# A change to a kernel

A Trainium2 kernel in raw Bass. Each change is traced through the code before it is run; then its result is given, and at the end why.

## The inputs

From the reference program:

~~~python
kernel_name = 'mk_decoder_preln_d2_seqx_r8_a7f19c'
~~~

The reference program's inputs, by name, type and shape:

~~~text
x: float32 [16, 128, 128]
ctx_1024: float32 [16, 77, 128]
mask_BxS2_bf1: bool [16, 77]
mask_BxS2_ik0: int32 [16, 77]
L0_attn_t_k: float32 [128, 128]
L0_attn_t_v: float32 [128, 128]
L0_attn_t_q: float32 [128, 128]
L0_attn_W1: float32 [32, 128]
L0_attn_b1: float32 [32]
L0_attn_W2: float32 [128, 32]
L0_attn_b2: float32 [128]
L0_xattn_Wq: float32 [128, 128]
L0_xattn_Wk: float32 [128, 128]
L0_xattn_Wv: float32 [128, 128]
L0_xattn_Wo: float32 [128, 128]
L0_xattn_bo: float32 [128]
L0_xattn_g1: float32 [128]
L0_xattn_b1: float32 [128]
L0_xattn_g2: float32 [128]
L0_xattn_b2: float32 [128]
L0_ffn_W_router: float32 [128, 8]
L0_ffn_b_router: float32 [8]
L0_ffn_W1: float32 [8, 128, 512]
L0_ffn_b1: float32 [8, 512]
L0_ffn_W2: float32 [8, 512, 128]
L0_ffn_b2: float32 [8, 128]
L1_attn_Wq: float32 [128, 128]
L1_attn_Wk: float32 [64, 128]
L1_attn_Wv: float32 [64, 128]
L1_attn_Wo: float32 [128, 128]
L1_attn_bo: float32 [128]
L1_xattn_Wq: float32 [128, 128]
L1_xattn_bq: float32 [128]
L1_xattn_Wk: float32 [128, 128]
L1_xattn_bk: float32 [128]
L1_xattn_Wv: float32 [128, 128]
L1_xattn_bv: float32 [128]
L1_ffn_gate_w: float32 [8, 128]
L1_ffn_w1: float32 [8, 512, 128]
L1_ffn_b1: float32 [8, 512]
L1_ffn_w2: float32 [8, 128, 512]
L1_ffn_b2: float32 [8, 128]
~~~

## The kernel

This version passes the check below. Parts that the changes do not touch are left out, as marked.

~~~python
import concourse.bass as bass
from concourse import mybir
from contextlib import ExitStack, contextmanager
F32 = mybir.dt.float32
F32R = mybir.dt.float32r
BF16 = mybir.dt.bfloat16
I32 = mybir.dt.int32
U8 = mybir.dt.uint8
ALU = mybir.AluOpType
ACT = mybir.ActivationFunctionType
AX = mybir.AxisListType
NB = 16
P = 128
TC = 77
NH = 16
# ... lines 16 to 21 stand in the diff
FF = 512
FC = FF // P
EPS = 1e-5
# ... lines 25 to 32 left out
ROWS = ["x0_o", "s1_o", "x1_v", "s_b2"]
def wait(eng, sem, value):
    if isinstance(value, int) and value <= 0:
        return
    eng.wait_ge(sem, value)
def pass_waits(eng, m):
    eng.sem_inc(m["passed"], 1)
class Steps:
    def __init__(self, eng, sem, b, per):
        self.eng, self.sem, self.base, self.per, self.n = eng, sem, b * per, per, 0
    def done(self, ins):
        self.n += 1
        assert self.n <= self.per
        ins.then_inc(self.sem, 1)
        self.eng.wait_ge(self.sem, self.base + self.n)
    def end(self):
        assert self.n == self.per, (self.n, self.per)
def staggered(eng, stages, first=6):
    lags = [lag for lag, _ in stages]
    last = NB + min(min(lags), 0) // 2 * 2
    def peeled(k):
        for lag, stage in stages:
            if 0 <= k - lag < NB:
                stage(k - lag, (k - lag) % 2)
    for k in range(min(lags), first):
        peeled(k)
    with eng.Fori(0, (last - first) // 2) as i:
        for u in range(2):
            for lag, stage in stages:
                stage(i * 2 + (first + u - lag), (first + u - lag) % 2)
    for k in range(last, NB + max(lags)):
        peeled(k)
def build(nc, t, out):
    ctx = ExitStack()
    with ctx:
        def sb(name, shape, dt=F32):
            return ctx.enter_context(nc.sbuf_tensor(name, shape, dt))
        def sem(name):
            return ctx.enter_context(nc.semaphore(name))
# ... lines 72 to 75 left out
        rows = sb("rows", [1, len(ROWS), P])
# ... lines 77 to 80 left out
        headsel = sb("headsel", [P, 3, HG])
        alibi = sb("alibi", [P, NH, P], BF16)
        m = dict(x=x, sq=sq, half=half, cols=cols, rows=rows, ones=ones, ones_bf=ones_bf,
                 ident_bf=ident_bf, half_power=half_power, headsel=headsel, alibi=alibi)
# ... lines 85 to 95 stand in the diff
        for q in (0, 1):
            m[f"b1_{q}"] = sb(f"b1_{q}", [P, NE, FC])
            m[f"b2_{q}"] = sb(f"b2_{q}", [P, NE])
# ... lines 99 to 110 left out
        masks_placed = sem("masks_placed")
        loaded_context = sem("loaded_context")
        loaded_rest = sem("loaded_rest")
        stored = sem("stored")
        m.update(masks_placed=masks_placed, loaded_scan=loaded_scan, loaded_mask=loaded_mask, loaded_context=loaded_context, loaded_rest=loaded_rest,
                 stored=stored)
# ... lines 117 to 128 left out
        m.update(w_hi=hi, w_lo=lo)
        yield
def load_and_scan(nc, t, m):
    x = m["x"]
    eye, ones = m["eye"], m["ones"]
    GS = 4
    ctx = ExitStack()
    with ctx:
        def sb(name, shape, dt=F32):
            return ctx.enter_context(nc.sbuf_tensor(name, shape, dt))
        def ps(name, c):
            return c.enter_context(nc.psum_tensor(name, [P, 512], F32))
        sems = []
        def sem(name):
            sems.append(nc.alloc_semaphore(name=name))
            return sems[-1]
        def flat(tile, g):
            return tile[:, GS * g:GS * (g + 1), :].rearrange("p b d -> p (b d)")
# ... lines 147 to 154 left out
        qT = sb("qT", [P, NB, P])
        e0T = sb("e0T", [P, NB, P])
        set_pool, set_dve = sem("scan_set_pool"), sem("scan_set_dve")
# ... lines 158 to 163 stand in the diff
        e0T_ready, e0T_sb, z_ready, z_sb = sem("s_e0T"), sem("s_e0T_sb"), sem("s_z"), sem("s_z_sb")
        q_ready, q_added = sem("s_q"), sem("s_q_added")
        c_counted, c_centred, c_rstd_ready, c_normed = (
            sem(n) for n in ("c_counted", "c_centred", "c_rstd_ready", "c_normed"))
        c_turned, cT_sb, k_ready, k_sb, v0_ready, v0_sb, v1_ready, v1_sb = (
            sem(n) for n in ("c_turned", "c_cT_sb", "c_k", "c_k_sb", "c_v0", "c_v0_sb", "c_v1", "c_v1_sb"))
        SCAN_LOADS = 6
        with ExitStack() as pctx:
            def csb(name, shape):
                return pctx.enter_context(nc.sbuf_tensor(name, shape, F32))
            c_stats, c_mv = csb("c_stats", [TC, GS, 6]), csb("c_mv", [TC, NB, 2])
            c_var, c_rstd = csb("c_var", [TC, NB]), csb("c_rstd", [TC, NB])
            xn, xnT = csb("xn", [P, NB, P]), csb("xnT", [P, NB, P])
# ... lines 177 to 182 stand in the diff
            mk_0 = pctx.enter_context(nc.sbuf_tensor("mk_0", [NB, TC], BF16))
            mk_1 = pctx.enter_context(nc.sbuf_tensor("mk_1", [NB, 3, TC], BF16))
            groups = range(NB // GS)
            def normalise_all(dve, src, rows, st, mv_, rstd_, out, s_counted, s_centred, s_rstd, s_normed, loaded):
                for g in groups:
                    if loaded is not None:
                        dve.wait_ge(loaded[g], 16)
                    wait(dve, s_centred, GS * g)
                    for j in range(GS):
                        nc.vector.bn_stats(st[:, j, :], src[:, GS * g + j, :]).then_inc(s_counted, 1)
# ... lines 193 to 203 left out
            def rstd_all(pool, rows, mv_, var_, rstd_, s_centred, s_rstd):
                for g in groups:
                    of = slice(GS * g, GS * (g + 1))
# ... lines 207 to 210 left out
            with ExitStack() as pc:
                p_x, p_zT, p_qT, p_e0T, p_z, p_q = (ps(f"p_{n}", pc) for n in ("x", "zT", "qT", "e0T", "z", "q"))
                with nc.Block() as block:
                    @block.sync
                    def _(sp):
                        def load(dst, src, s):
                            sp.dma_start(dst, src).then_inc(s, 16)
                        ls = m["loaded_scan"]
                        NS = 4
# ... lines 220 to 223 left out
                        lc = m["loaded_context"]
                        load(c[:, :, :], t["ctx"].rearrange("b p d -> p b d"), lc)
                        load(ctxT[:, :, :], t["ctxT"], lc)
# ... lines 227 to 233 stand in the diff
                        load(w2[:, :], t["scan_w2"], ls)
                        load(b1c[:, :], t["scan_b1"].rearrange("(p a) -> p a", a=1), ls)
                        load(b1r[:, :], t["scan_b1"].rearrange("(a p) -> a p", a=1), ls)
                        lm = m["loaded_mask"]
                        load(mk_u8[:, :], t["mask_0"], lm)
                        load(mk_i32[:, :], t["mask_1"], lm)
# ... lines 240 to 246 stand in the diff
                            for r in range(2):
                                rest.append((m["half"][:, j, :, :].rearrange("p (k r) d -> p k r d", r=2)[:, :, r, :],
                                             t["halves"][j].rearrange("p (k d) -> p k d", d=DH)))
# ... lines 250 to 259 left out
                    def _(pool):
                        nc.gpsimd.memset(m["half_power"][:, :], -0.5).then_inc(set_pool, 1)
                        pool.wait_ge(set_pool, 1)
                        rstd_all(pool, P, mv, var, rstd, centred, rstd_ready)
# ... lines 264 to 269 stand in the diff
                    def _(dve):
                        normalise_all(dve, x, P, stats, mv, rstd, xn, counted, centred, rstd_ready, normed, loaded_x)
                        dve.wait_ge(loaded_squares, 16)
                        nc.vector.tensor_tensor(tkv[:, :], m["w"]("tk"), m["w"]("tv"), ALU.subtract).then_inc(set_dve, 1)
                        nc.vector.tensor_copy(m["ident_bf"][:, :], eye).then_inc(set_dve, 1)
                        for g in groups:
                            dve.wait_ge(q_ready, g + 1)
                            nc.vector.tensor_tensor(flat(x, g), p_q[:, :], flat(x, g), ALU.add).then_inc(q_added, 1)
                            if g == 0:
                                dve.wait_ge(m["loaded_context"], 96)
                                normalise_all(dve, c, TC, c_stats, c_mv, c_rstd, c, c_counted, c_centred, c_rstd_ready, c_normed, None)
                    @block.scalar
                    def _(act):
                        def copy(s, done, to, bank):
                            act.wait_ge(s, g + 1)
                            nc.scalar.activation(to, bank, ACT.Copy).then_inc(done, 1)
                        for g in groups:
                            copy(turned, xnT_sb, flat(xnT, g), p_x[:, :])
                            copy(zT_ready, zT_sb, flat(zT, g), p_zT[:, :])
                            copy(qT_ready, qT_sb, flat(qT, g), p_qT[:, :])
                            copy(e0T_ready, e0T_sb, flat(e0T, g), p_e0T[:, :])
                            copy(z_ready, z_sb, flat(z, g), p_z[:, :])
                    @block.tensor
                    def _(pe):
                        mm = nc.tensor.matmul
                        pe.wait_ge(loaded_squares, 16)
                        def turn(g):
                            wait(pe, xnT_sb, g)
                            pe.wait_ge(normed, GS * (g + 1))
                            for j in range(GS):
                                last = nc.tensor.transpose(p_x[:, P * j:P * (j + 1)], xn[:, GS * g + j, :], eye)
                            last.then_inc(turned, 1)
                        turn(0)
                        for g in groups:
# ... lines 304 to 317 left out
                            for j in range(GS):
                                last = nc.tensor.transpose(p_z[:, P * j:P * (j + 1)], zT[:, GS * g + j, :], eye)
                            last.then_inc(z_ready, 1)
                            pe.wait_ge(qT_sb, g + 1)
                            wait(pe, q_added, g)
                            for j in range(GS):
                                last = nc.tensor.transpose(p_q[:, P * j:P * (j + 1)], qT[:, GS * g + j, :], eye)
                            last.then_inc(q_ready, 1)
            with ExitStack() as pc:
# ... lines 327 to 334 stand in the diff
                        sp.dma_start(m["mask_0"][0:1, :, :].rearrange("a b k -> a (b k)"), mk_0[:, :]).then_inc(m["masks_placed"], 16)
                        for r in range(3):
                            sp.dma_start(m["mask_1"][r:r + 1, :, :].rearrange("a b k -> a (b k)"), mk_1[:, r, :]).then_inc(m["masks_placed"], 16)
                    @block.tensor
                    def _(pe):
                        mm = nc.tensor.matmul
                        pe.wait_ge(m["loaded_context"], 96)
                        def turn(g):
                            wait(pe, cT_sb, g)
                            pe.wait_ge(c_normed, GS * (g + 1))
# ... lines 345 to 366 stand in the diff
                        def copy_cT(g):
# ... lines 368 to 374 stand in the diff
                            if g + 1 < len(groups):
# ... lines 376 to 390 stand in the diff
def scan(nc, m, pre, sems):
    x, eye, ones = m["x"], m["eye"], m["ones"]
    ctx = ExitStack()
    with ctx:
        def sb(name, shape, dt=F32):
            return ctx.enter_context(nc.sbuf_tensor(f"s_{name}", shape, dt))
        def sem(name):
            sems.append(nc.alloc_semaphore(name=f"t_{name}"))
            return sems[-1]
# ... lines 400 to 413 left out
        p_aT, p_aqT, p_a, p_eT, p_e, p_g1, p_g2, p_out = (
            ctx.enter_context(nc.psum_tensor(f"p_{n}", [P, 512], F32)) for n in ("aT", "aqT", "a", "eT", "e", "g1", "g2", "out"))
# ... lines 416 to 419 left out
        set_up, z_copied, zT_copied = sem("set_up"), sem("z_copied"), sem("zT_copied")
# ... lines 421 to 428 left out
        def at(tile, b):
            return tile[:, bass.ds(b, 1), :].rearrange("p a d -> p (a d)")
# ... lines 431 to 437 left out
        with nc.Block() as block:
            @block.gpsimd
            def _(pool):
# ... lines 441 to 458 left out
            def _(dve):
# ... lines 460 to 534 left out
            def _(pe):
# ... lines 536 to 591 left out
def attention(nc, m, name, T, mask, mask_rows, exp_scale, sel, experts_of=None, q=None):
    x = m["x"]
    eye, ones, ones_bf = m["eye"], m["ones"], m["ones_bf"]
    own = name == "s1"
    L = 1 if own else 0
    GW = HG * T
    ctx = ExitStack()
    with ctx:
        def sb(n, shape, dt=F32):
            return ctx.enter_context(nc.sbuf_tensor(f"{name}_{n}", shape, dt))
        def sem(n):
            return ctx.enter_context(nc.semaphore(f"{name}_{n}"))
# ... lines 604 to 606 left out
        rstd = sb("rstd", [P, 2, 1])
        xn = sb("xn", [P, 2, P])
        xT = sb("xT", [P, P])
# ... lines 610 to 623 stand in the diff
        p_pT = ctx.enter_context(nc.psum_tensor(f"{name}_p_pT", [P, 2, 512], F32))
        p_in = ctx.enter_context(nc.psum_tensor(f"{name}_p_in", [P, 512], F32))
        p_o = ctx.enter_context(nc.psum_tensor(f"{name}_p_o", [P, 512], F32))
        scores = p_s[:, :, 0:GW].rearrange("p g (h k) -> p g h k", k=T)
        pi_x, pi_inv = p_in[:, 0:P], p_in[:, 3 * P:4 * P]
        pi_q, pi_k, pi_v = p_in[:, 0:P], p_in[:, P:2 * P], p_in[0:T, 2 * P:3 * P]
        po_mix, po_out = p_o[:, 0:P], p_o[:, P:2 * P]
        set_up = sem("set_up")
# ... lines 632 to 635 left out
        q_sb, k_sb, v_sb = sem("q_sb"), sem("k_sb"), sem("v_sb")
        scored, top_done, shifted, exped = sem("scored"), sem("top_done"), sem("shifted"), sem("exped")
        summed = sem("summed")
        p_turned, pT_sb, mixed = sem("p_turned"), sem("pT_sb"), sem("mixed")
        o_done, projected_o, res_done = sem("o_done"), sem("projected_o"), sem("res_done")
        if own:
            v_flat = sb("v_flat", [T, 2, P])
            v_flat_sb = sem("v_flat_sb")
        if experts_of:
            w_raw = sb("w_raw", [P, 2, FF])
            w_loaded = [sem(f"w_loaded_{u}") for u in range(2)]
# ... lines 647 to 654 stand in the diff
                if experts_of:
                    for b in range(2 * NE):
                        e, p = b // 2, b % 2
                        wait(sp, w_lo_ready, b - 1)
                        if p == 0:
                            sp.dma_start(w_raw[:, p, :], experts_of[f"w1_{q}"][e]).then_inc(w_loaded[p], 16)
                        else:
                            sp.dma_start(w_raw[:, p, :].rearrange("p (k d) -> p k d", d=P),
                                         experts_of[f"w2_{q}"][e].rearrange("(k p) d -> p k d", p=P)).then_inc(w_loaded[p], 16)
            @block.gpsimd
            def _(pool):
                def rstd_of(b, p):
                    pool.wait_ge(counted, (b + 1) * 2)
                    pass_waits(pool, m)
                    nc.gpsimd.tensor_scalar(var[:, p, :], mv[:, p, 1:2], EPS, None, ALU.add).then_inc(in_pool, 1)
                    pool.wait_ge(in_pool, b * 2 + 1)
                    nc.gpsimd.tensor_tensor(rstd[:, p, :], var[:, p, :], m["half_power"][:, 0:1], ALU.pow).then_inc(in_pool, 1)
                def copy_mask(b, p):
                    if mask:
                        wait(pool, scored, b - 1)
                        pass_waits(pool, m)
                        nc.gpsimd.tensor_copy(m_fix[0:mask_rows, p, :], at(m[mask], b)[0:mask_rows, :]).then_inc(copied, 1)
# ... lines 677 to 696 stand in the diff
                        pass_waits(pool, m)
                        nc.gpsimd.tensor_tensor(at(x, b), at(x, b), m[f"bo_{name}"][:, :], ALU.add).then_inc(biased, 1)
                staggered(pool, [(-1, rstd_of), (0, add_bias), (0, copy_mask), (0, set_zero), (L + 1, copy_v)])
            @block.vector
            def _(dve):
                def count(b, p):
                    s = Steps(dve, counted, b, 2)
                    s.done(nc.vector.bn_stats(stats[:, p, :], at(x, b)))
                    pass_waits(dve, m)
# ... lines 706 to 712 left out
                def masked_k(b, p):
                    if own:
                        dve.wait_ge(projected, b + 1)
                        src = pi_k[:, 0:T]
                    else:
                        src = at(m[f"kT_{name}"], b)
# ... lines 719 to 721 left out
                def copy_q(b, p):
                    dve.wait_ge(projected, b + 1)
                    wait(dve, scored, b - 1)
                    to = qT[:, p, :, :]
                    src = pi_q.unsqueeze(1).to_broadcast([P, NG, P])
                    groups = m["headsel"][:, 2, :].unsqueeze(2).to_broadcast([P, NG, P])
                    if name == "x1":
                        nc.vector.scalar_tensor_tensor(to, src, m["col"]("x1_bq"), groups, ALU.add, ALU.mult).then_inc(q_sb, 1)
                    else:
                        nc.vector.tensor_tensor(to, src, groups, ALU.mult).then_inc(q_sb, 1)
                def copy_v(b, p):
                    if own:
                        dve.wait_ge(projected, b + 1)
                        wait(dve, v_sb, b - 1)
                        nc.vector.tensor_copy(v_flat[:, p, :], pi_v).then_inc(v_flat_sb, 1)
                def find_top(b, p):
                    dve.wait_ge(scored, b + 1)
# ... lines 739 to 752 stand in the diff
                    s.end()
                def weights_lo(b, p):
                    if experts_of:
                        dve.wait_ge(w_hi_ready, b + 1)
                        nc.vector.tensor_tensor(at(m["w_lo"], b), w_raw[:, p, :], at(m["w_hi"], b), ALU.subtract).then_inc(w_lo_ready, 1)
                def scale_out(b, p):
                    dve.wait_ge(mixed, b + 1)
                    dve.wait_ge(inv_sb, b + 1)
                    wait(dve, projected_o, b)
                    nc.vector.tensor_tensor(oT[:, :], po_mix, invT[:, :], ALU.mult).then_inc(o_done, 1)
# ... lines 763 to 775 left out
            def _(act):
                def turn_in(b, p):
# ... lines 778 to 780 left out
                    if name == "x0":
                        nc.scalar.activation(xT[:, :], pi_x, ACT.Identity, bias=m["col"]("x0_b1"), scale=m["col"]("x0_g1")).then_inc(turned_sb, 1)
                    else:
                        nc.scalar.activation(xT[:, :], pi_x, ACT.Copy).then_inc(turned_sb, 1)
                def turn_inv(b, p):
                    act.wait_ge(inv_turned, b + 1)
                    wait(act, o_done, b)
                    nc.scalar.activation(invT[:, :], pi_inv, ACT.Copy).then_inc(inv_sb, 1)
                def weights_hi(b, p):
                    if experts_of:
# ... lines 791 to 810 stand in the diff
                def bank_read(n):
                    if isinstance(n, int):
# ... lines 813 to 815 left out
                def turn_in(b, p):
                    pe.wait_ge(normed, b + 1)
# ... lines 818 to 824 stand in the diff
                    pe.wait_ge(turned_sb, b + 1)
                    wait(pe, inv_sb, b - 1 - L)
                    last = mm(pi_q, m["w"](name + "_q"), xT[:, :], start=True, stop=True)
                    if own:
                        wk, wv = (m["half"][:, j, :, :].rearrange("p h d -> p (h d)") for j in range(2))
                        mm(pi_k[:, 0:T], wk, xT[:, :], start=True, stop=True)
                        last = mm(pi_v, xT[:, :], wv, start=True, stop=True)
                    last.then_inc(projected, 1)
                def score(groups):
                    def run(b, p):
# ... lines 835 to 841 stand in the diff
                            to = p_s[:, g, 0:GW]
                            if mask:
                                r = slice(0, mask_rows)
# ... lines 845 to 849 left out
                            last = mm(to, qT[:, p, g, :], kT[:, p, :, :].rearrange("p h k -> p (h k)"), start=False, stop=True)
                        if groups[-1] == NG - 1:
                            last.then_inc(scored, 1)
# ... lines 853 to 874 stand in the diff
                    pe.wait_ge(o_done, b + 1)
                    if name == "x1":
# ... lines 877 to 885 stand in the diff
    s = Steps(pool, masks, 0, MASK_STEPS)
    pool.wait_ge(m["loaded_mask"], 32)
    s.done(g.tensor_scalar(f[:, :], u8[:, :], -1.0, 3e38, ALU.add, ALU.mult))
# ... lines 889 to 895 left out
def experts(nc, m, q, out):
    x, eye, ones = m["x"], m["eye"], m["ones"]
    GT = 4
    groups = range(NB // GT)
# ... lines 900 to 902 left out
    with ctx:
        def sb(n, shape, dt=F32):
            return ctx.enter_context(nc.sbuf_tensor(f"f{q}_{n}", shape, dt))
        def sem(n):
            return ctx.enter_context(nc.semaphore(f"f{q}_{n}"))
        def ps(n, shape, c):
            return c.enter_context(nc.psum_tensor(f"f{q}_{n}", shape, F32))
        def at(tile, b):
            return tile[:, bass.ds(b, 1), :].rearrange("p a d -> p (a d)")
        def flat(tile, g):
            return tile[:, GT * g:GT * (g + 1), :].rearrange("p b d -> p (b d)")
# ... lines 914 to 935 left out
        with ExitStack() as pctx:
            xn = pctx.enter_context(nc.sbuf_tensor(f"f{q}_xn", [P, 2, GT, P], F32))
            xT = pctx.enter_context(nc.sbuf_tensor(f"f{q}_xT", [P, 2, GT, P], F32))
            p_t = ps("p_t", [P, 2, 512], pctx)
            p_l = ps("p_l", [P, 512], pctx)
            with nc.Block() as block:
                @block.gpsimd
                def _(pool):
                    for g in groups:
                        of = slice(GT * g, GT * (g + 1))
                        pool.wait_ge(centred, GT * (g + 1))
                        nc.gpsimd.tensor_scalar(var[:, of], mv[:, of, 1:2].rearrange("p b a -> p (b a)"), EPS, None, ALU.add).then_inc(rstd_ready, 1)
                        pool.wait_ge(rstd_ready, 2 * g + 1)
                        nc.gpsimd.tensor_tensor(rstd[:, of], var[:, of], m["half_power"][:, 0:GT], ALU.pow).then_inc(rstd_ready, 1)
                @block.vector
                def _(dve):
# ... lines 952 to 985 left out
                def _(act):
                    for g in groups:
                        act.wait_ge(turned, g + 1)
                        wait(act, routed, g - 1)
                        wait(act, lo_ready, g - 1)
                        nc.scalar.activation(xT[:, g % 2, :, :].rearrange("p b d -> p (b d)"), p_t[:, g % 2, :], ACT.Copy).then_inc(xT_sb, 1)
                        nc.scalar.activation(flat(xT_hi, g), p_t[:, g % 2, :], ACT.Copy).then_inc(hi_ready, 1)
# ... lines 993 to 1011 left out
        with ExitStack() as pctx:
# ... lines 1013 to 1019 left out
            with nc.Block() as block:
# ... lines 1021 to 1071 left out
                def _(act):
                    def run(g):
                        for e in range(NE):
                            n = g * NE + e
                            for k in range(FC):
                                act.wait_ge(h_ready, FC * n + k + 1)
                                wait(act, h_lo_ready, FC * n + k - 1)
                                nc.scalar.activation(h[:, k % 2, :], p_h[:, k, :], ACT.Relu, bias=b1[:, e, k:k + 1]).then_inc(h_sb, 1)
                                if k == 0:
                                    wait(act, yT_ready, n - 1)
                                nc.scalar.activation(h_hi[:, e % 2, k, :], p_h[:, k, :], ACT.Relu,
                                                     bias=b1[:, e, k:k + 1]).then_inc(h_hi_ready, 1)
                                if isinstance(g, int) and (e, k) == (1, 2):
                                    act.wait_ge(gap_ready, 1)
                                    nc.scalar.activation(egap[:, :], gap[:, :], ACT.Exp).then_inc(router_act, 1)
                    over_groups(act, run)
                @block.vector
                def _(dve):
# ... lines 1090 to 1158 left out
                def _(sp):
                    if out is not None:
                        for g in range(NB // GT):
                            sp.wait_ge(combined, GT * NE * (g + 1))
                            sp.dma_start(out[GT * g:GT * (g + 1)].rearrange("b p d -> p b d"),
                                         x[:, GT * g:GT * (g + 1), :]).then_inc(m["stored"], 16)
                        sp.wait_ge(m["stored"], 16 * (NB // GT))
def kernel(**inputs):
# ... lines 1167 to 1172 left out
    T = lambda w: np.ascontiguousarray(np.swapaxes(w, -1, -2))
    squares = {"ident": np.eye(P, dtype=np.float32),
               "tk": T(a["L0_attn_t_k"]), "tv": T(a["L0_attn_t_v"]), "tq": T(a["L0_attn_t_q"]),
               "x0_q": T(a["L0_xattn_Wq"]), "x0_k": T(a["L0_xattn_Wk"]), "x0_v": T(a["L0_xattn_Wv"]),
               "x0_o": T(a["L0_xattn_Wo"]), "s1_q": T(a["L1_attn_Wq"]), "s1_o": T(a["L1_attn_Wo"]),
               "x1_q": T(a["L1_xattn_Wq"]), "x1_k": T(a["L1_xattn_Wk"]), "x1_v": T(a["L1_xattn_Wv"])}
# ... lines 1179 to 1184 stand in the diff
        "x": a["x"], "ctx": a["ctx_1024"],
        "ctxT": np.ascontiguousarray(a["ctx_1024"].transpose(2, 0, 1)),
        "squares": np.stack([squares[k] for k in SQUARES]),
# ... lines 1188 to 1190 left out
        "rows": np.stack([a[k] for k in ("L0_xattn_bo", "L1_attn_bo", "L1_xattn_bv", "L0_attn_b2")]),
        "scan_w1T": T(a["L0_attn_W1"]), "scan_w2T": T(a["L0_attn_W2"]), "scan_w2": a["L0_attn_W2"],
        "scan_b1": a["L0_attn_b1"],
# ... lines 1194 to 1199 stand in the diff
        "w1_1": T(a["L1_ffn_w1"]), "w2_1": T(a["L1_ffn_w2"]), "b1_1": a["L1_ffn_b1"], "b2_1": T(a["L1_ffn_b2"]),
        "wr_1": T(a["L1_ffn_gate_w"]),
# ... lines 1202 to 1212 left out
~~~

## The check

Each version is built for the chip and then run in the instruction-level simulator with its race detector on. The run must end, and the outputs must be finite and agree with the reference within bounds. A version can fail by a data race, a semaphore race, a deadlock, NaN or inf, wrong values, a read of memory that it has not written, or a refusal by the build. The simulator fills memory that was never written with NaN and refuses most reads of bytes that still belong to an earlier tile.

## Change 1, to the kernel above

~~~diff
--- before.py
+++ after.py
@@ -16,6 +16,8 @@
 DH = P // NH
 NG = 4
 HG = NH // NG
+KM, KR = P // 2, P // 8
+KL = TC - KM
 R = P // NG
 HID = 32
 NE = 8
@@ -85,11 +87,14 @@
         m["eye"] = sq[:, SQUARES.index("ident"), :]
         ctx_k = sb("ctx_k", [P, 2, NB, TC])
         ctx_v = sb("ctx_v", [P, 2, NB, P])
-        m["x1_bv"] = sb("x1_bv", [TC, P])
+        ctx_vr = sb("ctx_vr", [P, 2, NB, P])
+        keep_v = sb("keep_v", [P, 2 * DH])
+        keep_vr = sb("keep_vr", [P, 8 * DH])
+        m["x1_bv"] = sb("x1_bv", [P, P])
         m["bo_x0"], m["bo_s1"] = sb("bo_x0", [P, P]), sb("bo_s1", [P, P])
-        m.update(ctx_k=ctx_k, ctx_v=ctx_v)
+        m.update(ctx_k=ctx_k, ctx_v=ctx_v, ctx_vr=ctx_vr, keep_v=keep_v, keep_vr=keep_vr)
         for q in (0, 1):
-            m[f"kT_x{q}"], m[f"v_x{q}"] = ctx_k[:, q, :, :], ctx_v[0:TC, q, :, :]
+            m[f"kT_x{q}"], m[f"v_x{q}"], m[f"vr_x{q}"] = ctx_k[:, q, :, :], ctx_v[:, q, :, :], ctx_vr[:, q, :, :]
         m["w"] = lambda name: sq[:, SQUARES.index(name), :]
         m["row"] = lambda name: rows[0:1, ROWS.index(name), :]
         m["col"] = lambda name: cols[:, COLS.index(name):COLS.index(name) + 1]
@@ -158,6 +163,7 @@
         masks = sem("scan_masks")
         loaded_x = [sem(f"loaded_x{g}") for g in range(NB // GS)]
         loaded_squares = sem("loaded_squares")
+        last_zero, ordered = sem("last_zero"), [sem("ordered_0"), sem("ordered_1")]
         counted, centred, rstd_ready, normed = sem("s_counted"), sem("s_centred"), sem("s_rstd"), sem("s_normed")
         turned, xnT_sb = sem("s_turned"), sem("s_xnT_sb")
         zT_ready, zT_sb, qT_ready, qT_sb = sem("s_zT"), sem("s_zT_sb"), sem("s_qT"), sem("s_qT_sb")
@@ -177,6 +183,8 @@
             c = csb("c", [TC, NB, P])
             cnT = csb("cnT", [P, NB, TC])
             ctxT = csb("ctxT", [P, NB, TC])
+            first = csb("first", [P, 2, GS, P])
+            last = csb("last", [P, 2, GS, P])
             mk_u8 = pctx.enter_context(nc.sbuf_tensor("mk_u8", [NB, TC], U8))
             mk_i32 = pctx.enter_context(nc.sbuf_tensor("mk_i32", [NB, TC], I32))
             mk_f = csb("mk_f", [NB, TC])
@@ -227,7 +235,7 @@
                         load(m["sq"][:, NS:, :], t["squares"][NS:].rearrange("n p d -> p n d"), lc)
                         load(m["cols"][:, :], t["cols"], lc)
                         load(m["rows"][:, :, :], t["rows"].rearrange("(a n) d -> a n d", a=1), lc)
-                        load(m["x1_bv"][:, :], t["rows"][ROWS.index("x1_v"):ROWS.index("x1_v") + 1, :].to_broadcast([TC, P]), lc)
+                        load(m["x1_bv"][:, :], t["rows"][ROWS.index("x1_v"):ROWS.index("x1_v") + 1, :].to_broadcast([P, P]), lc)
                         load(w1T[:, :], t["scan_w1T"], ls)
                         load(w2T[0:HID, :], t["scan_w2T"], ls)
                         load(w2T[HID:HID + 1, :], t["rows"][ROWS.index("s_b2"):ROWS.index("s_b2") + 1, :], ls)
@@ -240,7 +248,7 @@
                         lr = m["loaded_rest"]
                         rest = [(m[f"bo_{n}"][:, :], t["rows"][ROWS.index(n + "_o"):ROWS.index(n + "_o") + 1, :].to_broadcast([P, P]))
                                 for n in ("x0", "s1")]
-                        rest += [(m["headsel"][:, :, :], t["head_select"]),
+                        rest += [(m["keep_v"][:, :], t["keep_v"]), (m["keep_vr"][:, :], t["keep_vr"]), (m["headsel"][:, :, :], t["head_select"]),
                                 (m["alibi"][:, :, :], t["alibi"]),
                                 (m["countdown"][:, :], t["countdown"])]
                         for j in range(len(HALVES)):
@@ -264,6 +272,7 @@
                         for n, (tile, value) in enumerate(((ones[:, :], 1.0), (m["ones_bf"][:, :], 1.0))):
                             nc.gpsimd.memset(tile, value).then_inc(set_pool, 1)
                             pool.wait_ge(set_pool, n + 2)
+                        nc.gpsimd.memset(last[:, :, :, :], 0.0).then_inc(last_zero, 1)
                         rstd_all(pool, TC, c_mv, c_var, c_rstd, c_centred, c_rstd_ready)
                         mask_rows(nc, pool, m, masks, mk_u8, mk_i32, mk_f, mk_0, mk_1)
                     @block.vector
@@ -327,8 +336,23 @@
                 p_c = ps("p_c", pc)
                 p_k = [ps(f"p_k{q}", pc) for q in range(2)]
                 p_v = [ps(f"p_v{q}", pc) for q in range(2)]
+                p_r = [ps(f"p_r{q}", pc) for q in range(2)]
                 GC = GS * TC
+                def order(copy, q, src, g, *how):
+                    of = slice(GS * g, GS * (g + 1))
+                    copy(first[:, q, :, :].rearrange("p b (r k) -> p b r k", k=KM),
+                         src[:, of, 0:KM].unsqueeze(2).to_broadcast([P, GS, P // KM, KM]), *how).then_inc(ordered[q], 1)
+                    copy(last[:, q, :, :].rearrange("p b (r k) -> p b r k", k=KR)[:, :, :, 0:KL],
+                         src[:, of, KM:TC].unsqueeze(2).to_broadcast([P, GS, P // KR, KL]), *how).then_inc(ordered[q], 1)
                 with nc.Block() as block:
+                    @block.gpsimd
+                    def _(pool):
+                        pool.wait_ge(last_zero, 1)
+                        for g in groups:
+                            pool.wait_ge(m["loaded_context"], 96)
+                            wait(pool, v1_ready, g)
+                            wait(pool, ordered[1], 2 * g)
+                            order(nc.gpsimd.tensor_copy, 1, ctxT, g)
                     @block.sync
                     def _(sp):
                         sp.wait_ge(masks, MASK_STEPS)
@@ -345,22 +369,25 @@
                             for j in range(GS):
                                 last = nc.tensor.transpose(p_c[:, TC * j:TC * (j + 1)], c[:, GS * g + j, :], m["eye"][0:TC, 0:TC])
                             last.then_inc(c_turned, 1)
+                        def values(g, q):
+                            pe.wait_ge(ordered[q], 2 * g + 2)
+                            for j in range(GS):
+                                of = slice(P * j, P * (j + 1))
+                                mm(p_v[q][:, of], first[:, q, j, :], m["w"](f"x{q}_v"), start=True, stop=True)
+                                ins = mm(p_r[q][:, of], last[:, q, j, :], m["w"](f"x{q}_v"), start=True, stop=True)
+                            return ins
                         turn(0)
                         for g in groups:
                             wait(pe, k_sb, 2 * g)
                             mm(p_k[1][:, 0:GC], m["w"]("x1_k"), flat(ctxT, g), start=True, stop=True).then_inc(k_ready, 1)
-                            wait(pe, v1_sb, g)
-                            for j in range(GS):
-                                last = mm(p_v[1][0:TC, P * j:P * (j + 1)], ctxT[:, GS * g + j, :], m["w"]("x1_v"), start=True, stop=True)
-                            last.then_inc(v1_ready, 1)
+                            wait(pe, v1_sb, 2 * g)
+                            values(g, 1).then_inc(v1_ready, 1)
                             pe.wait_ge(cT_sb, g + 1)
                             mm(p_k[0][:, 0:GC], m["w"]("x0_k"), flat(cnT, g), start=True, stop=True).then_inc(k_ready, 1)
                             if g + 1 < len(groups):
                                 turn(g + 1)
-                            wait(pe, v0_sb, g)
-                            for j in range(GS):
-                                last = mm(p_v[0][0:TC, P * j:P * (j + 1)], cnT[:, GS * g + j, :], m["w"]("x0_v"), start=True, stop=True)
-                            last.then_inc(v0_ready, 1)
+                            wait(pe, v0_sb, 2 * g)
+                            values(g, 0).then_inc(v0_ready, 1)
                     @block.scalar
                     def _(act):
                         ck = m["ctx_k"]
@@ -368,7 +395,13 @@
                             act.wait_ge(c_turned, g + 1)
                             nc.scalar.activation(flat(cnT, g), p_c[:, 0:GC], ACT.Identity,
                                                  bias=m["col"]("x0_b2"), scale=m["col"]("x0_g2")).then_inc(cT_sb, 1)
+                        act.wait_ge(last_zero, 1)
+                        def order_c(g):
+                            act.wait_ge(cT_sb, g + 1)
+                            wait(act, v0_ready, g)
+                            order(nc.scalar.activation, 0, cnT, g, ACT.Copy)
                         copy_cT(0)
+                        order_c(0)
                         for g in groups:
                             act.wait_ge(k_ready, 2 * g + 1)
                             nc.scalar.activation(flat(ck[:, 1, :, :], g), p_k[1][:, 0:GC], ACT.Identity, bias=m["col"]("x1_bk")).then_inc(k_sb, 1)
@@ -376,15 +409,18 @@
                                 copy_cT(g + 1)
                             act.wait_ge(k_ready, 2 * g + 2)
                             nc.scalar.activation(flat(ck[:, 0, :, :], g), p_k[0][:, 0:GC], ACT.Copy).then_inc(k_sb, 1)
+                            if g + 1 < len(groups):
+                                order_c(g + 1)
                     @block.vector
                     def _(dve):
-                        cv = m["ctx_v"][0:TC, :, :, :]
                         for g in groups:
                             dve.wait_ge(v1_ready, g + 1)
-                            nc.vector.tensor_tensor(cv[:, 1, GS * g:GS * (g + 1), :], p_v[1][0:TC, :].rearrange("k (b d) -> k b d", d=P),
-                                                    m["x1_bv"][:, :].unsqueeze(1).to_broadcast([TC, GS, P]), ALU.add).then_inc(v1_sb, 1)
+                            for to, bank in ((m["ctx_v"], p_v[1]), (m["ctx_vr"], p_r[1])):
+                                nc.vector.tensor_tensor(to[:, 1, GS * g:GS * (g + 1), :], bank[:, :].rearrange("k (b d) -> k b d", d=P),
+                                                        m["x1_bv"][:, :].unsqueeze(1).to_broadcast([P, GS, P]), ALU.add).then_inc(v1_sb, 1)
                             dve.wait_ge(v0_ready, g + 1)
-                            nc.vector.tensor_copy(flat(cv[:, 0, :, :], g), p_v[0][0:TC, :]).then_inc(v0_sb, 1)
+                            for to, bank in ((m["ctx_v"], p_v[0]), (m["ctx_vr"], p_r[0])):
+                                nc.vector.tensor_copy(flat(to[:, 0, :, :], g), bank[:, :]).then_inc(v0_sb, 1)
         scan(nc, m, dict(z=z, zT=zT, qT=qT, e0T=e0T), sems)
         nc.clear_and_free_semaphores(sems)
         nc.all_engine_barrier()
@@ -610,14 +646,22 @@
         qT = sb("qT", [P, 2, NG, P])
         kT = sb("kT", [P, 2, HG, T])
         top = sb("top", [P, NH])
-        prob = sb("prob", [P, 2, NH, T])
-        pT = sb("pT", [P, NG, HG, P])
-        total = sb("total", [P, NH])
+        prob = sb("prob", [P, 2, NH * T if own else (NH // 2 + NH // 8) * P])
+        chunks = NH if own else NH // 2 + NH // 8
+        sets = [range(c, min(c + 4, chunks)) for c in range(0, chunks, 4)]
+        NS = len(sets)
+        pT = sb("pT", [P, chunks, P])
+        total, total_last = sb("total", [P, NH]), sb("total_last", [P, NH])
+        SUMS = 3 if own else 5
         inv = sb("inv", [P, NH])
         inv_wide = sb("inv_wide", [P, NH, DH])
         invT = sb("invT", [P, P])
         oT = sb("oT", [P, P])
-        v = sb("v", [P, 2, NH, P])
+        parts = [(0, T, 0, T)] if own else [(0, KM, 0, KM), (NH * KM, KR, KM, TC)]
+        def prob_of(p, part):
+            at_, width, k0, k1 = part
+            return prob[:, p, at_:at_ + NH * width].rearrange("p (h k) -> p h k", k=width)[:, :, 0:k1 - k0]
+        v = sb("v", [P, 2, chunks, P])
         if mask:
             m_fix = sb("m_fix", [3, 2, TC], BF16)
         p_s = ctx.enter_context(nc.psum_tensor(f"{name}_p_s", [P, NG, 512], F32))
@@ -647,8 +691,9 @@
             w_hi_ready, w_lo_ready = sem("w_hi_ready"), sem("w_lo_ready")
         def at(tile, b):
             return tile[:, bass.ds(b, 1), :].rearrange("p a d -> p (a d)")
-        def diagonal(tile, p):
-            return tile[0:T, p, :, :].rearrange("k h (g d) -> k (h g) d", d=DH)[:, 0:NH * NH:NH + 1, :]
+        def blocks(p, first, n, rows_of):
+            flat = v[:, p, first:first + n, :].rearrange("k c (g d) -> k (c g) d", d=rows_of)
+            return flat[:, 0:n * P // rows_of:P // rows_of + 1, :]
         with nc.Block() as block:
             @block.sync
             def _(sp):
@@ -677,20 +722,23 @@
                 def copy_v(b, p):
                     if own:
                         pool.wait_ge(v_flat_sb, b + 1)
-                        src = v_flat[:, p, :]
-                    else:
-                        src = at(m[f"v_{name}"], b)
+                        wait(pool, mixed, b - 1)
+                        pass_waits(pool, m)
+                        nc.gpsimd.tensor_copy(blocks(p, 0, NH, DH), v_flat[:, p, :].rearrange("k (h d) -> k h d", d=DH)).then_inc(v_sb, 1)
+                        return
                     wait(pool, mixed, b - 1)
-                    pass_waits(pool, m)
-                    nc.gpsimd.tensor_copy(diagonal(v, p), src.rearrange("k (h d) -> k h d", d=DH)).then_inc(v_sb, 1)
-                pool.wait_ge(m["loaded_rest"], 16 * m["n_rest"])
-                pool.wait_ge(m["masks_placed"], 64)
+                    for src, keep, first, n, width in ((m[f"v_{name}"], m["keep_v"], 0, NH // 2, 2 * DH),
+                                                       (m[f"vr_{name}"], m["keep_vr"], NH // 2, NH // 8, 8 * DH)):
+                        pass_waits(pool, m)
+                        nc.gpsimd.tensor_tensor(blocks(p, first, n, width), at(src, b).rearrange("k (c f) -> k c f", f=width),
+                                                keep[:, :].unsqueeze(1).to_broadcast([P, n, width]), ALU.mult).then_inc(v_sb, 1)
                 def set_zero(b, p):
                     if isinstance(b, int) and b == 0:
                         nc.gpsimd.memset(v[:, :, :, :], 0.0).then_inc(set_up, 1)
                         pool.wait_ge(set_up, 1)
-                        nc.gpsimd.memset(pT[:, :, :, :], 0.0).then_inc(set_up, 1)
-                        pool.wait_ge(set_up, 2)
+                        if not own:
+                            nc.gpsimd.memset(prob[:, :, NH * KM:], 0.0).then_inc(set_up, 1)
+                            pool.wait_ge(set_up, 2)
                 def add_bias(b, p):
                     if name != "x1":
                         pool.wait_ge(normed, b + 1)
@@ -739,14 +787,22 @@
                     nc.vector.tensor_reduce(top[:, :].rearrange("p (g h) -> p g h", h=HG), scores, AX.X, ALU.max).then_inc(top_done, 1)
                 def shift(b, p):
                     dve.wait_ge(top_done, b + 1)
-                    wait(dve, p_turned, NG * (b - 1))
-                    nc.vector.tensor_tensor(prob[:, p, :, :].rearrange("p (g h) k -> p g h k", h=HG), scores,
-                                            top[:, :].rearrange("p (g h) -> p g h", h=HG).unsqueeze(3).to_broadcast([P, NG, HG, T]),
-                                            ALU.subtract).then_inc(shifted, 1)
+                    wait(dve, p_turned, NS * (b - 1))
+                    if not own and isinstance(b, int) and b == 0:
+                        dve.wait_ge(set_up, 2)
+                    for part in parts:
+                        k0, k1 = part[2:]
+                        ins = nc.vector.tensor_tensor(prob_of(p, part).rearrange("p (g h) k -> p g h k", h=HG), scores[:, :, :, k0:k1],
+                                                      top[:, :].rearrange("p (g h) -> p g h", h=HG).unsqueeze(3).to_broadcast([P, NG, HG, k1 - k0]),
+                                                      ALU.subtract)
+                        ins.then_inc(shifted, 1)
                 def sum_up(b, p):
-                    dve.wait_ge(exped, b + 1)
-                    s = Steps(dve, summed, b, 3)
-                    s.done(nc.vector.tensor_reduce(total[:, :], prob[:, p, :, :], AX.X, ALU.add))
+                    dve.wait_ge(exped, len(parts) * (b + 1))
+                    s = Steps(dve, summed, b, SUMS)
+                    s.done(nc.vector.tensor_reduce(total[:, :], prob_of(p, parts[0]), AX.X, ALU.add))
+                    if not own:
+                        s.done(nc.vector.tensor_reduce(total_last[:, :], prob_of(p, parts[1]), AX.X, ALU.add))
+                        s.done(nc.vector.tensor_tensor(total[:, :], total[:, :], total_last[:, :], ALU.add))
                     s.done(nc.vector.reciprocal(inv[:, :], total[:, :]))
                     wait(dve, inv_turned, b)
                     s.done(nc.vector.tensor_copy(inv_wide[:, :, :], inv[:, :].unsqueeze(2).to_broadcast([P, NH, DH])))
@@ -791,20 +847,22 @@
                         act.wait_ge(w_loaded[p], (b - p) * 8 + 16)
                         nc.scalar.activation(at(m["w_hi"], b), w_raw[:, p, :], ACT.Copy).then_inc(w_hi_ready, 1)
                 def exps(b, p):
-                    act.wait_ge(shifted, b + 1)
-                    pr = prob[:, p, :, :].rearrange("p h k -> p (h k)")
-                    nc.scalar.activation(pr, pr, ACT.Exp, scale=exp_scale).then_inc(exped, 1)
+                    for n, part in enumerate(parts):
+                        act.wait_ge(shifted, len(parts) * b + n + 1)
+                        nc.scalar.activation(prob_of(p, part), prob_of(p, part), ACT.Exp, scale=exp_scale).then_inc(exped, 1)
                 def copy_pT(groups):
                     def run(b, p):
-                        if isinstance(b, int) and b == 0:
-                            act.wait_ge(set_up, 2)
                         for g in groups:
-                            act.wait_ge(p_turned, NG * b + g + 1)
+                            act.wait_ge(p_turned, NS * b + g + 1)
                             wait(act, mixed, b)
-                            nc.scalar.activation(pT[0:T, g, :, :].rearrange("k h q -> k (h q)"), p_pT[0:T, g % 2, :], ACT.Copy).then_inc(pT_sb, 1)
+                            of = slice(sets[g][0], sets[g][-1] + 1)
+                            nc.scalar.activation(pT[:, of, :].rearrange("k c q -> k (c q)"), p_pT[:, g % 2, 0:P * len(sets[g])],
+                                                 ACT.Copy).then_inc(pT_sb, 1)
                     return run
-                staggered(act, [(L + 2, copy_pT((0, 1))), (0, weights_hi), (L + 2, copy_pT((2,))), (0, turn_in),
-                                (L + 2, turn_inv), (L + 2, copy_pT((3,))), (L + 1, exps)])
+                if own:
+                    staggered(act, [(3, copy_pT((0, 1))), (3, copy_pT((2,))), (0, turn_in), (3, turn_inv), (3, copy_pT((3,))), (2, exps)])
+                else:
+                    staggered(act, [(2, copy_pT((0, 1))), (0, weights_hi), (2, copy_pT((2,))), (0, turn_in), (2, turn_inv), (1, exps)])
             @block.tensor
             def _(pe):
                 mm = nc.tensor.matmul
@@ -818,7 +876,7 @@
                     bank_read(b)
                     nc.tensor.transpose(pi_x, xn[:, p, :], eye).then_inc(turned, 1)
                 def turn_inv(b, p):
-                    pe.wait_ge(summed, 3 * b + 3)
+                    pe.wait_ge(summed, SUMS * (b + 1))
                     bank_read(b + 2 + L)
                     nc.tensor.transpose(pi_inv, inv_wide[:, :, :].rearrange("p h d -> p (h d)"), eye).then_inc(inv_turned, 1)
                 def project(b, p):
@@ -835,7 +893,7 @@
                         if groups[0] == 0:
                             pe.wait_ge(q_sb, b + 1)
                             pe.wait_ge(k_sb, b + 1)
-                            wait(pe, shifted, b)
+                            wait(pe, shifted, len(parts) * b)
                             if mask:
                                 pe.wait_ge(copied, b + 1)
                         for g in groups:
@@ -853,22 +911,22 @@
                     return run
                 def turn_p(groups):
                     def run(b, p):
-                        pe.wait_ge(exped, b + 1)
+                        pe.wait_ge(exped, len(parts) * (b + 1))
                         for g in groups:
-                            wait(pe, pT_sb, NG * b + g - 1)
-                            for h in range(HG):
-                                last = nc.tensor.transpose(p_pT[0:T, g % 2, h * P:(h + 1) * P], prob[:, p, HG * g + h, :], eye)
+                            wait(pe, pT_sb, NS * b + max(g - 1, 0))
+                            for c in sets[g]:
+                                last = nc.tensor.transpose(p_pT[:, g % 2, P * (c % 4):P * (c % 4 + 1)], prob[:, p, P * c:P * (c + 1)], eye)
                             last.then_inc(p_turned, 1)
                     return run
                 def mix(g):
                     def run(b, p):
                         if g == 0:
                             wait(pe, res_done, b)
-                            pe.wait_ge(v_sb, b + 1)
-                        pe.wait_ge(pT_sb, NG * b + g + 1)
-                        for h in range(HG * g, HG * (g + 1)):
-                            last = mm(po_mix, v[:, p, h, :], pT[:, g, h % HG, :], start=h == 0, stop=h == NH - 1)
-                        if g == NG - 1:
+                            pe.wait_ge(v_sb, (1 if own else 2) * (b + 1))
+                        pe.wait_ge(pT_sb, NS * b + g + 1)
+                        for c in sets[g]:
+                            last = mm(po_mix, v[:, p, c, :], pT[:, c, :], start=c == 0, stop=c == chunks - 1)
+                        if g == NS - 1:
                             last.then_inc(mixed, 1)
                     return run
                 def project_o(b, p):
@@ -877,9 +935,13 @@
                         mm(po_out, oT[:, :], eye, start=True, stop=True).then_inc(projected_o, 1)
                     else:
                         mm(po_out, oT[:, :], m["w"](name + "_o"), start=True, stop=True).then_inc(projected_o, 1)
-                staggered(pe, [(L + 1, score((0, 1))), (L + 2, turn_p((0, 1))), (L + 3, project_o), (L + 1, score((2, 3))),
-                               (L + 2, mix(0)), (L + 2, turn_p((2,))), (0, turn_in), (L + 2, turn_inv), (L + 2, mix(1)),
-                               (L + 2, turn_p((3,))), (0, project), (L + 2, mix(2)), (L + 2, mix(3))])
+                if own:
+                    staggered(pe, [(2, score((0, 1))), (3, turn_p((0, 1))), (4, project_o), (2, score((2, 3))), (3, mix(0)),
+                                   (3, turn_p((2,))), (0, turn_in), (3, turn_inv), (3, mix(1)), (3, turn_p((3,))),
+                                   (0, project), (3, mix(2)), (3, mix(3))])
+                else:
+                    staggered(pe, [(1, score((0, 1))), (2, turn_p((0, 1))), (3, project_o), (1, score((2, 3))), (2, mix(0)),
+                                   (2, turn_p((2,))), (0, turn_in), (2, turn_inv), (2, mix(1)), (0, project), (2, mix(2))])
 MASK_STEPS = 8
 def mask_rows(nc, pool, m, masks, u8, i32, f, first, second):
     g = nc.gpsimd
@@ -1179,6 +1241,7 @@
     head = np.arange(P) // DH
     select = (head[:, None] % HG == np.arange(HG)[None, :]).astype(np.float32)
     group = (head[:, None] // HG == np.arange(NG)[None, :]).astype(np.float32)
+    row = np.arange(P)[:, None]
     slopes = 2.0 ** -(np.arange(NH) + 1.0)
     dist = np.abs(np.arange(P)[:, None] - np.arange(P)[None, :])
     t = {
@@ -1194,6 +1257,8 @@
         "mask_0": a["mask_BxS2_bf1"].view(np.uint8), "mask_1": a["mask_BxS2_ik0"],
         "head_select": np.stack([select, select / np.float32(SQRT_DH), group], axis=1).astype(np.float32),
         "alibi": (-dist[:, None, :] * slopes[None, :, None]).astype(ml_dtypes.bfloat16),
+        "keep_v": (row // KM == np.arange(2 * DH)[None, :] // DH).astype(np.float32),
+        "keep_vr": (row // KR == np.arange(8 * DH)[None, :] // DH).astype(np.float32),
         "countdown": np.tile(np.arange(NE, 0, -1, dtype=np.float32), (P, 1)),
         "w1_0": a["L0_ffn_W1"], "w2_0": a["L0_ffn_W2"], "b1_0": a["L0_ffn_b1"], "b2_0": T(a["L0_ffn_b2"]),
         "wr_0": a["L0_ffn_W_router"], "br_0": a["L0_ffn_b_router"],
~~~

### Trace

1. The hunks in order:
- Constants KM=64, KR=16, KL=13.
- New SBUF `ctx_vr`, `keep_v`, `keep_vr`; `x1_bv` grows to 128 rows.
- Semaphores `last_zero` and `ordered[0..1]`; tiles `first` and `last`.
- The bias load is widened, and two loads join `rest`.
- Pool zeroes `last`. The second block gains `p_r`, `order`, a Pool program and PE `values`. ACT gains `order_c`, and DVE evacuates four banks per group.
- Attention gets new shapes for `prob`, `pT` and `v`, plus `parts`, `sets`, `blocks` and `total_last`.
- Pool `copy_v` multiplies by the keep tables, and two Pool waits vanish beside it. `set_zero` clears the tail of `prob` instead of `pT`.
- DVE `shift` and `sum_up`, ACT `exps` and `copy_pT`, PE `turn_p`, `mix` and the stage lists are recounted.
- The host adds `row`, `keep_v`, `keep_vr`.

2. Are the key layouts right? `first` repeats keys 0..63 twice (2 x 64 = 128). `last` repeats 13 keys eight times at pitch 16 (8 x 16 = 128). DH is 8. Columns 13..15 of each pitch stay zero from `memset(last[:, :, :, :], 0.0)`, so those rows of the projection are 0, or the bias for x1: finite.

3. Is `last` bound correctly? In `turn` it is a local of `turn`. `values` assigns only `of` and `ins`, and the removed lines took away the assignments in the enclosing PE function, so it reads the SBUF tile. The first block's PE function has its own local. The names resolve.

4. PSUM in the second block: p_c, two p_k, two p_v, two p_r make 7 banks of 8. Each matmul has `start=True` and nothing accumulates later, so clearing bits over a bank costs nothing. The Trainium skill's zero region clears bits, not data, so earlier column blocks survive.

5. Counts in that block. g=0: Pool increments `ordered[1]` to 2 and PE waits for 2. g=1: Pool waits `v1_ready` 1 and `ordered[1]` 2, then PE waits for 4. g=3: PE waits for 8. `v1_sb` rises by two per group and PE waits `2 * g`; `v0_sb` likewise. ACT `order_c(g + 1)` waits `v0_ready` g+1, which PE reaches through `ordered[0]` 2g+2, already given by `order_c(g)`. At g=3 ACT has no further order. No cycle appears. The `loaded_context` count is still 96, since one load only changed width.

6. Do `blocks` pick the diagonal? x case: n=8, width 16, giving 64 blocks and step 9: 0,9,...,63, eight of them. Second: n=2, width 64, giving 4 blocks and step 3: 0,3. Own: 256 blocks, step 17, sixteen. `keep_v` is row//64 == col//8 over 16 columns; `keep_vr` is row//16 == col//8 over 64 columns. These match the head inside each chunk: `prob` holds head h at 64h, then at 1024+16h, so chunk 8 carries heads 0..7.

7. Is the padding of `prob` written? The x case has 10 chunks, 1280 elements. `memset(prob[:, :, NH * KM:], 0.0)` covers 1024..1279 for both p. `shift` at b=0 waits `set_up` 2, and subsequent shifts follow on DVE. `exps` covers only the 13 valid keys, so padding stays 0 and adds nothing. In the own case `prob` has 16 x 128 with no padding, and `set_up` reaches 1 without a printed waiter for 2.

8. Attention counts. x: `sets` are 4,4,2 chunks, NS=3. b=0: set 0 in bank 0, set 1 in bank 1, set 2 in bank 0 after `pT_sb` >= 1. b=1: set 0 waits 3, which covers b=0's set 2. b=15: set 0 waits 45, set 2 waits 46. Own, NS=4: set 3 waits 4b+2, covering set 1. `shift` waits `p_turned` NS(b-1), enough for a two-slot `prob`. `score` waits `shifted` 2b, both parts of the preceding batch. `sum_up` takes five steps and PE waits 5(b+1). `v_sb` gains two per x batch, and `mix` waits 2(b+1). ACT and PE stage lists drop set 3 in the x case, and `mix(2)` increments `mixed`. These agree.

9. Operands: Pool touches only SBUF. `shift` has one PSUM input. Transposes are 128 x 128 with `eye`. Set 2 fills 256 columns. Legal.

10. Now the removed lines: `pool.wait_ge(m["loaded_rest"], 16 * m["n_rest"])` and `pool.wait_ge(m["masks_placed"], 64)`. They were not inside a stage but in the Pool program ahead of `staggered(pool, ...)`. Neither reappears among the added lines. Which reads did they cover? In x0 at b=0: `add_bias` reads `m["bo_x0"]`; `copy_mask` reads `at(m[mask], b)`, written by the `masks_placed` DMAs; `copy_v` now reads `m["keep_v"]` and `m["keep_vr"]`. The first and the last two arrive in `rest`.

11. Does another chain carry the order? Pool waits: `rstd_of` on `counted` (DVE bn_stats of x), `add_bias` on `normed`, `copy_mask` on `scored` (none at b=0), `copy_v` on `mixed` (none at b=0). None of the printed producers waits for `loaded_rest`. DVE `copy_q` reads `headsel`, also in `rest`, after `projected` only. Previously its order ran Pool wait, `rstd_of`, `normed`, `turned`, `turned_sb`, `projected`. So the Pool wait was the root of order for the other engines too, `headsel` included.

12. Could the barrier after `scan` serve? `nc.all_engine_barrier()` aligns engines; a DMA is complete only at its semaphore's full count, as the Trainium skill says about DMA ordering. For the masks, SP issues four DMAs in the second block and its printed program ends with no wait on `masks_placed`. Parts of scan's Pool, DVE and PE programs and the end of the first SP program are left out. A wait there could order these reads, but no printed line shows one.

13. Effect: the long scan probably lets the data arrive in time, so values may look right. The race detector looks at order, and the first x0 reads of `bo_x0`, the mask tile and `headsel` against the DMA writes have none.

14. Weighing: layout, counts, banks and names close. What stays open is the pair of deleted waits, with a new operand, `keep_v`, added to the same load set. The forecast is a data race in the first attention between Pool or DVE reads and the `rest` and mask DMAs; it would be wrong only if an unprinted line already waits for them.

Verdict before the run: it fails with a data race (chance of passing: 22 in 100).

### Result

The version failed with a data race.

~~~text
RaceCondition: Single-core race (core 0)
READ(bo_x0) without proper synchronization with prior op WRITE(bo_x0) that updates loaded_rest to 16, but this READ only waited on loaded_rest >= 0. The prior op is SDMA packets on HWDGE queue of SP (qSPDynamicHW) engines 0,1,2,3,4,5,6,7,8,9,10,11,12,13,14,15 (#19 on engine 0).
Prior Instruction I-71 :  SP DMACopy out=[dt.float32@bo_x0_set:[[128, 128], [1, 128]]] in=[dt.float32@in_rows_set:[[0, 128], [1, 128]]] queue=qSPDynamicHW mode=Copy oob_is_err=True cce_op=AluOpType.bypass single_packet=False ant_dge_precooked=True  update:S[loaded_rest]+=16
Current Instruction I-1269 :  PL TensorTensor out=[dt.float32@x_set:[[2048, 128], [1, 128]]] in=[dt.float32@x_set:[[2048, 128], [1, 128]], dt.float32@bo_x0_set:[[128, 128], [1, 128]]] op=AluOpType.add  update:S[x0_biased]++1
~~~

## Trying a fix

Steps 10 and 11 found this. The message's Pool add in I-1269 reads `bo_x0` at `loaded_rest` >= 0, while SP's I-71 raises it to 16. Both deleted waits must return before `staggered(pool, ...)`, covering the masks as well.

~~~diff
--- before.py
+++ after.py
@@ -733,4 +733,6 @@
                         nc.gpsimd.tensor_tensor(blocks(p, first, n, width), at(src, b).rearrange("k (c f) -> k c f", f=width),
                                                 keep[:, :].unsqueeze(1).to_broadcast([P, n, width]), ALU.mult).then_inc(v_sb, 1)
+                pool.wait_ge(m["loaded_rest"], 16 * m["n_rest"])
+                pool.wait_ge(m["masks_placed"], 64)
                 def set_zero(b, p):
                     if isinstance(b, int) and b == 0:
~~~

The waits run once at the head of each attention's Pool program, before `rstd_of`, so `bo_x0`, both keep tables and the masks are ordered directly, and `headsel` through `in_pool`. Four mask DMAs give 64. `n_rest` likely counts the list with its two new entries; a fixed count there would be too small. The recounts of `shifted`, `v_sb` and `pT_sb` close by hand, but a second fault after this early stop remains possible. Chance of passing: 85 in 100.

The patched version passed the check.

The run confirms that the two restored waits suffice for the check; it was not run on a chip. The patch cures the missing order and keeps the new layouts. "Both deleted waits must return" says more than the run: the `masks_placed` wait was not tested alone. The value of `n_rest` was a guess at a left-out line, which the pass bears out. Waits inside the first `add_bias` and `copy_mask` would be another place, but `headsel` would need its own.

## Why change 1 failed

The rule is in the DMA page of the Trainium skill: data has landed only once the completion semaphore holds its full increment. Before the change, two Pool waits ahead of the staggered stages supplied this, and the other engines inherited it through `in_pool`. The missing order is real on a chip: a late load would feed old bytes into `x`, though the scan before it may usually hide this (not run).

The trace in hindsight. The forecast was right. Steps 10 and 11 decided it, by asking what the deleted waits covered and following `add_bias` to `normed`.

Two small claims are false. Step 3, "assigns only `of` and `ins`": `values` also binds `j`; `last` still resolves to the tile. Step 11, "after `projected` only": `copy_q` also has `wait(dve, scored, b - 1)`, which is empty at b=0, so the finding stands.

Steps 11 and 12 depended on left-out lines. The result settles that none of them orders the `bo_x0` read. It leaves open whether `masks_placed` was waited for elsewhere, and the patched version, which has both waits, does not settle that either. Its pass does bear out the layouts and counts of steps 2 to 9 under the check.

To carry over. When a change removes waits, list every DMA-loaded tile those waits covered, on the waiting engine and downstream, and find for each first read a remaining wait on the load's full count that the read is ordered after. Waits that stand between nested functions are easy to lose when those functions are rewritten.
